# A change to a kernel

A Trainium2 kernel in raw Bass. Each change is traced through the code before it is run; then its result is given, and at the end why.

## The inputs

From the reference program:

~~~python
kernel_name = 'mk_hybrid_d1_jaxref_r8_a1f707'
~~~

The reference program's inputs, by name, type and shape:

~~~text
L0_attn_a_x: float32 [8, 512, 128]
L0_attn_a_Wq: float32 [128, 128]
L0_attn_a_Wk: float32 [128, 128]
L0_attn_a_Wv: float32 [128, 128]
L0_attn_a_g_scale: float32 []
L0_attn_b_Wq: float32 [128, 1024]
L0_attn_b_Wk: float32 [128, 1024]
L0_attn_b_Wv: float32 [128, 1024]
L0_attn_b_Wo: float32 [1024, 128]
L0_attn_b_rel_bias_table: float32 [32, 16]
L0_ffn_w_router: float32 [128, 8]
L0_ffn_w1: float32 [8, 128, 512]
L0_ffn_b1: float32 [8, 512]
L0_ffn_w2: float32 [8, 512, 128]
L0_ffn_b2: float32 [8, 128]
~~~

## The kernel

This version passes the check below. Parts that the changes do not touch are left out, as marked.

~~~python
import math
from contextlib import ExitStack
import numpy as np
import concourse.bass as bass
from concourse import mybir
F32 = mybir.dt.float32
F32R = mybir.dt.float32r
BF16 = mybir.dt.bfloat16
I32 = mybir.dt.int32
ALU = mybir.AluOpType
ACT = mybir.ActivationFunctionType
AX = mybir.AxisListType
P = 128
B, S, D = 8, 512, 128
TB = S // P
NT = B * TB
N_TOK = B * S
HEADS = 16
DA = D // HEADS
VW = 32
DH = 64
PAIRS = HEADS // 2
# ... lines 23 to 25 left out
E_N, TOPK = 8, 2
# ... lines 27 to 36 left out
class Signal:
    BASE = 1
    made = []
    def __init__(self, sem, per, primed=True):
        self.sem, self.per, self.base = sem, per, self.BASE if primed else 0
        if primed:
            Signal.made.append(self)
    def at(self, b, k):
        return self.base + b * self.per + k
# ... lines 46 to 48 left out
def wait(eng, signal, b, k):
    eng.wait_ge(signal.sem, signal.at(b, k))
class Chain:
    def __init__(self, eng, sem):
        self.eng, self.sem, self.n = eng, sem, 0
# ... lines 54 to 61 left out
class NormSignals:
    def __init__(self, sem, tag):
        self.step = Signal(sem(f"ln_step_{tag}"), 2 * TB)
        self.var = Signal(sem(f"ln_var_{tag}"), 1)
        self.rstd = Signal(sem(f"ln_rstd_{tag}"), 1)
        self.ready = Signal(sem(f"xn_ready_{tag}"), TB)
def norm_buffers(sb, tag):
    return dict(stats=sb(f"ln_stats_{tag}", [P, TB, 6]), moments=sb(f"ln_moments_{tag}", [P, TB, 2]),
                var=sb(f"ln_vareps_{tag}", [P, TB]), rstd=sb(f"ln_r_{tag}", [P, TB]))
def norm_pool(nc, pool, g, sig, buf, b):
    wait(pool, sig.var, b, 1)
    nc.gpsimd.tensor_tensor(buf["rstd"][:, :], buf["var"][:, :], g["neg_half"][:, 0:TB],
                            ALU.pow).then_inc(sig.rstd.sem, 1)
class Router:
    STATS, MOMENTS, VAR, ROWS, TURNED = TB, 2 * TB, 2 * TB + 1, 3 * TB + 1, 3 * TB + 2
    TOP, SHIFTED = TURNED + 1, TURNED + 2
    FIRST, SECOND = SHIFTED + 1, SHIFTED + 7
    CHOSEN = SHIFTED + 12
    BEFORE = CHOSEN + 1 + TB
# ... lines 81 to 87 stand in the diff
        def wide(name, *lead):
            return own(name, [P, *lead, TB, E_N])
# ... lines 90 to 96 stand in the diff
        self.oh, self.prod = wide("oh", TOPK), wide("prod", TOPK)
        self.over, self.place = wide("over"), wide("place")
        self.before = own("before", [P, TB + 1, E_N])
        self.rev, self.base = own("rev", [P, E_N]), own("base", [P, E_N])
        self.token_no = own("token_no", [P, NT, 1], I32)
        self.top, self.wm, self.tot, self.rtot = [own(n, [P, TB]) for n in ("top", "wm", "tot", "rtot")]
        self.m, self.addr = own("m", [P, TOPK, TB]), own("addr", [P, TOPK, TB])
        self.slot = own("slot", [P, TOPK, TB], I32)
        self.const, self.w_in = sem(f"r_const{f}"), sem(f"r_w_in{f}")
        self.step = Signal(sem(f"r_step{f}"), self.SLOTS)
        self.pow_done = Signal(sem(f"r_pow{f}"), 1)
        self.turn_ps, self.logit_ps, self.count_ps = [Signal(sem(f"r_{n}{f}"), 1) for n in ("turn", "logits", "counts")]
        self.ex_ready = Signal(sem(f"r_ex{f}"), 1)
        self.copied = Signal(sem(f"r_copied{f}"), 1)
        self.scattered = Signal(sem(f"r_scattered{f}"), 16 * TOPK * TB, primed=False)
        self.rows_free = Signal(sem(f"r_rows_free{f}"), 1)
    def x_tile(self, b, i):
        return self.x[:, (b % self.held) * TB + i, :]
# ... lines 115 to 147 left out
    def copy_turned(self, dve, b, turned):
        wait(dve, self.turn_ps, b, 1)
        self.nc.vector.tensor_copy(self.xT[:, :], turned).then_inc(self.step.sem, 1)
    def shift(self, dve, b, logits):
        V = self.nc.vector
        wait(dve, self.logit_ps, b, 1)
# ... lines 154 to 156 left out
    def pick(self, dve, b, k):
        V, step = self.nc.vector, self.step
        values, at = ((self.ex, self.FIRST), (self.ex2, self.SECOND))[k]
# ... lines 160 to 162 left out
        wait(dve, step, b, at)
        V.tensor_tensor(self.eq[:, :, :], values[:, :, :], self.per_tile(self.m[:, k, :]), ALU.is_equal).then_inc(step.sem, 1)
        wait(dve, step, b, at + 1)
        V.tensor_tensor(self.rank[:, :, :], self.eq[:, :, :], self.per_expert(self.rev[:, :]), ALU.mult).then_inc(step.sem, 1)
        wait(dve, step, b, at + 2)
        V.tensor_reduce(self.wm[:, :], self.rank[:, :, :], AX.X, ALU.max).then_inc(step.sem, 1)
        wait(dve, step, b, at + 3)
        V.tensor_tensor(self.oh[:, k, :, :], self.per_expert(self.rev[:, :]), self.per_tile(self.wm[:, :]),
                        ALU.is_equal).then_inc(step.sem, 1)
        wait(dve, step, b, at + 4)
        if k == 0:
            V.scalar_tensor_tensor(out=self.ex2[:, :, :], in0=self.oh[:, 0, :, :], scalar=-2.0, in1=self.ex[:, :, :],
                                   op0=ALU.mult, op1=ALU.add).then_inc(step.sem, 1)
            wait(dve, step, b, at + 5)
# ... lines 177 to 217 left out
    def turn(self, pe, b, turned, free):
        wait(pe, self.step, b, self.ROWS)
        free()
        for i in range(TB):
            last = self.nc.tensor.transpose(turned[:, i * P:(i + 1) * P], self.rows[:, 0, i, 0:D], self.g["ident"][:, :])
        last.then_inc(self.turn_ps.sem, 1)
    def logits(self, pe, b, out, free):
# ... lines 225 to 227 left out
        for i in range(TB):
            last = self.nc.tensor.matmul(out[:, i * E_N:(i + 1) * E_N], self.xT[:, i * P:(i + 1) * P], self.w[:, :],
                                         start=True, stop=True)
        last.then_inc(self.logit_ps.sem, 1)
# ... lines 232 to 238 left out
    def exps(self, act, b):
        wait(act, self.step, b, self.SHIFTED)
        self.nc.scalar.activation(self.ex[:, :, :], self.shifted[:, :, :], ACT.Exp).then_inc(self.ex_ready.sem, 1)
# ... lines 242 to 261 left out
def setup(nc, g, sem):
    ident, ident_low, upper = g["ident"], g["ones"], g["upper"]
# ... lines 264 to 267 left out
    with ExitStack() as mem:
        onehot = mem.enter_context(nc.sbuf_tensor("bucket_onehot", [BUCKETS, REL], F32))
        table = mem.enter_context(nc.sbuf_tensor("bias_table", [BUCKETS, HEADS], F32))
        rows_ps = mem.enter_context(nc.psum_tensor("bias_rows_ps", [HEADS, REL], F32))
        block = mem.enter_context(nc.Block())
        @block.sync
        def _(sp):
            sp.dma_start(g["x_res"][:, :, :], g["x"].rearrange("b (t p) d -> p (b t) d", p=P)).then_inc(x_loaded, 16)
# ... lines 276 to 291 left out
        def _(pe):
            pe.wait_ge(table_in, 32)
            for q in range(2):
                last = nc.tensor.matmul(rows_ps[:, q * 512:q * 512 + 512], table[:, :],
                                        onehot[:, q * 512:q * 512 + 512], start=True, stop=True)
            last.then_inc(table_ps, 1)
        @block.gpsimd
        def _(pool):
            ch = Chain(pool, const_step)
            ch.step(nc.gpsimd.memset(blank[:, :, :], 0.0))
            ch.link(nc.gpsimd.memset(g["neg_half"][:, :], -0.5))
            nc.gpsimd.iota(blank[:, :, ROW - 1:ROW].bitcast(I32), pattern=[[0, CT], [0, 1]],
                           base=N_TOK, channel_multiplier=0).then_inc(zero_ready, 1)
            ch.step(nc.gpsimd.memset(ident[:, :], 0.0))
            ch.step(nc.gpsimd.memset(g["ones"][:, :], 1.0))
            ch.link(nc.gpsimd.memset(upper[:, :], 1.0))
            ch.step(nc.gpsimd.affine_select(out=ident[:, :], in_=ident[:, :], compare_op=ALU.not_equal,
                                            fill=1.0, base=0, pattern=[[-1, P]], channel_multiplier=1))
            ch.link(nc.gpsimd.affine_select(out=upper[:, :], in_=upper[:, :], compare_op=ALU.is_gt,
                                            fill=0.0, base=0, pattern=[[1, P]], channel_multiplier=-1))
            nc.gpsimd.memset(g["scratch"][:, :], 0.0).then_inc(g["consts_ready"], 1)
def attention_a(nc, g, sem):
    ctx = ExitStack()
    with ctx:
        def sb(name, shape, dt=F32):
            return ctx.enter_context(nc.sbuf_tensor(name, shape, dt))
# ... lines 318 to 324 stand in the diff
        xn_ready = Signal(sem("xn_ready_a"), TB)
        xn = sb("xn_a", [P, TB, D])
        xT = sb("xT_a", [D, S])
        w_raw = sb("w_raw", [P, 3, P])
        w3 = sb("w3", [P, 3 * D])
        squares = sb("squares", [P, TB * 2 * D])
        norms = sb("norms", [P, TB * 2 * HEADS])
        norms_c = sb("norms_c", [P, TB * 2 * HEADS])
        inv_norms = sb("inv_norms", [P, TB * 2 * HEADS])
        newton = sb("newton", [P, TB * 2 * HEADS])
        newton2 = sb("newton2", [P, TB * 2 * HEADS])
        qk_unit = sb("qk_unit", [P, TB, 2 * D])
        parts = sb("parts", [P, 3, 2, S], BF16)
        rest = sb("rest", [P, 2 * S])
        q_stack = sb("q_stack", [P, HEADS, S], BF16)
# ... lines 340 to 351 left out
        o_ps = ps("o_ps", S)
# ... lines 353 to 357 left out
        xT_ps = Signal(sem("xT_ps_a"), 1)
# ... lines 359 to 375 left out
        ROUTE_MORE = dict(turn=23, logits=25, exps=28, counts=31)
        ROUTE_LAST = dict(turn=13, logits=15, exps=18, counts=25)
# ... lines 378 to 387 left out
        def _(sp):
# ... lines 389 to 415 left out
            def store_x(b):
                wait(sp, res_done, b, GROUPS)
                sp.sem_inc(g["passed_sp"], 1)
                sp.dma_start(g["x_mid"].rearrange("(b t p) d -> b p t d", b=B, p=P)[bass.ds(b, 1), :, :, :].rearrange("o p t d -> (o p) t d"),
                             x_res[:, bass.ds(b * TB, TB), :]).then_inc(x_stored, 16)
# ... lines 421 to 490 left out
        def _(act):
# ... lines 492 to 497 left out
            def attend(b, before, more):
                at = ROUTE_MORE if more else ROUTE_LAST
                for c in range(NCH):
# ... lines 501 to 507 left out
                    nc.scalar.activation(probs[q % 2][:, c % 4, :], score_ps[c % 2][:, :], ACT.Exp,
# ... lines 509 to 511 left out
                    if before and c == at["exps"]:
# ... lines 513 to 520 left out
        def _(dve):
# ... lines 522 to 525 left out
            def prepare(b, stage):
                if stage == 0:
                    wait(dve, xT_ps, 0, b)
                    for i in range(TB):
# ... lines 530 to 532 left out
                        nc.vector.tensor_scalar(xn[:, i, :], x_res[:, t, :], mean, scale,
                                                ALU.subtract, ALU.mult).then_inc(xn_ready.sem, 1)
                elif stage == 1:
                    wait(dve, xT_ps, b, 1)
                    nc.vector.tensor_copy(xT[:, :], aux_ps[:, 0:S]).then_inc(xT_ready.sem, 1)
# ... lines 538 to 584 left out
            def statistics(lo, hi, n):
                for t in range(lo, hi):
                    nc.vector.bn_stats(stats[:, t, :], x_res[:, t, :]).then_inc(ln_step, 1)
# ... lines 588 to 592 left out
            def take(b, grp):
                wait(dve, av_done, b, 2 * grp + 2)
                nc.vector.tensor_copy(o_sb[:, :], o_ps[:, :]).then_inc(o_copied.sem, 1)
            def finish(b, grp):
# ... lines 597 to 604 left out
                x_part = x_res[:, bass.ds(b * TB, TB), grp * 4 * DA:(grp + 1) * 4 * DA]
# ... lines 606 to 677 left out
        def _(pe):
            pe.wait_ge(w_in, 48)
            for n in range(3):
                last = nc.tensor.transpose(t_ps[:, n * P:(n + 1) * P], w_raw[:, n, :], g["ident"][:, :])
            last.then_inc(w_ps, 1)
            pe.wait_ge(w_ready, 1)
            def prepare(b, stage):
                if stage == 0:
# ... lines 686 to 689 left out
                    for i in range(TB):
                        last = nc.tensor.transpose(aux_ps[:, i * P:(i + 1) * P], xn[:, i, :], g["ident"][:, :])
                    last.then_inc(xT_ps.sem, 1)
                elif stage == 1:
                    wait(pe, xT_ready, b, 1)
                    for i in range(TB):
                        last = nc.tensor.matmul(aux_ps[:, S + i * D:S + (i + 1) * D], xT[:, i * P:(i + 1) * P],
                                                w3[:, 2 * D:3 * D], start=True, stop=True)
                    last.then_inc(v_ps.sem, 1)
                elif stage == 2:
                    wait(pe, v_staged, b, 1)
                    for i in range(TB):
                        last = nc.tensor.matmul(aux_ps[:, i * 2 * D:(i + 1) * 2 * D], xT[:, i * P:(i + 1) * P],
                                                w3[:, 0:2 * D], start=True, stop=True)
                    last.then_inc(qk_ps.sem, 1)
                else:
                    wait(pe, unit_ready, b, 1)
                    for n in range(2):
                        for i in range(TB):
                            last = nc.tensor.transpose(aux_ps[:, n * S + i * P:n * S + (i + 1) * P],
                                                       qk_unit[:, i, n * D:(n + 1) * D], g["ident"][:, :])
                    last.then_inc(qkT_ps.sem, 1)
            def scores(b, c, before):
# ... lines 713 to 719 left out
                for n in range(2):
                    kt = half * 2 + n
                    last = nc.tensor.matmul(score_ps[c % 2][:, n * S:(n + 1) * S],
                                            k_stack[:, head, kt * P:(kt + 1) * P], q_stack[:, head, :],
                                            start=True, stop=True)
                last.then_inc(s_ready.sem, 1)
            def values(b, q, n):
# ... lines 727 to 732 left out
                for hh in range(4):
                    last = nc.tensor.matmul(o_ps[hh * VW:(hh + 1) * VW, :],
# ... lines 735 to 737 left out
                                            skip_group_check=True)
                if n == 1:
                    last.then_inc(av_done.sem, 1)
            def to_tokens(b, grp):
# ... lines 742 to 746 left out
                for i in range(TB):
                    last = nc.tensor.transpose(t_ps[:, i * P:(i + 1) * P], o_sb[:, i * P:(i + 1) * P],
                                               g["ident"][:, :])
                last.then_inc(oT_ps.sem, 1)
            turned, logits = aux_ps[:, 0:S], aux_ps[:, S:S + TB * E_N]
            counts = aux_ps[:, S + TB * E_N:S + 2 * TB * E_N]
            def attend(b, before, more):
                at = ROUTE_MORE if more else ROUTE_LAST
                for q in range(8):
# ... lines 756 to 759 left out
                    for part in range(4):
# ... lines 761 to 769 left out
                        if before and c == at["turn"]:
                            r.turn(pe, b - 1, turned, lambda: wait(pe, rest_ready, 0, b + 2) if more else None)
                        if before and c == at["logits"]:
                            r.logits(pe, b - 1, logits, lambda: None)
                        if before and c == at["counts"]:
# ... lines 775 to 787 left out
def experts(nc, g, sem, f, target):
    ctx = ExitStack()
    with ctx:
        def sb(name, shape, dt=F32):
            return ctx.enter_context(nc.sbuf_tensor(f"{name}_f{f}", shape, dt))
        def ps(name, cols):
            return ctx.enter_context(nc.psum_tensor(f"{name}_f{f}", [P, cols], F32))
        two = range(2)
# ... lines 796 to 798 left out
        rT = [sb(f"rT{n}", [D, CAP]) for n in two]
        hT = [sb(f"hT{n}", [P, HC, CAP]) for n in two]
        o_b = [sb(f"o_b{n}", [P, CT, D]) for n in two]
# ... lines 802 to 804 left out
        O_ps = [ps(f"O{n}", S) for n in two]
        rT_ps, rT_ready = sem(f"rT_ps{f}"), sem(f"rT_ready{f}")
        h_ps, h_ready = sem(f"h_ps{f}"), sem(f"h_ready{f}")
        o_ps, ob_ready, og_ready, sent = (sem(f"{n}{f}") for n in ("o_ps", "ob_ready", "og_ready", "e_sent"))
# ... lines 809 to 828 left out
        def _(pe):
            def turn(e):
# ... lines 831 to 833 left out
                for c in range(CT):
                    last = nc.tensor.transpose(T_ps[:, c * P:(c + 1) * P], rows[:, e, c, 0:D], g["ident"][:, :])
                last.then_inc(rT_ps, 1)
# ... lines 837 to 845 left out
            for e in range(E_N):
# ... lines 847 to 851 left out
                for c in range(CT):
                    for m in range(HC):
                        last = nc.tensor.matmul(O_ps[e % 2][:, c * D:(c + 1) * D], hT[e % 2][:, m, c * P:(c + 1) * P],
                                                w2[:, e, m, :], start=(m == 0), stop=(m == HC - 1))
                last.then_inc(o_ps, 1)
# ... lines 857 to 859 left out
        def _(act):
            for e in range(E_N):
# ... lines 862 to 865 left out
                if e >= 2:
                    act.wait_ge(o_ps, e - 1)
# ... lines 868 to 872 left out
        def _(dve):
            for e in range(E_N):
                dve.wait_ge(o_ps, e + 1)
# ... lines 876 to 884 left out
        def _(pool):
            for e in range(E_N):
                pool.wait_ge(og_ready, e + 1)
                if e >= 1:
                    pool.wait_ge(sent, 16 * CT * e)
                for c in range(CT):
                    nc.gpsimd.indirect_dma_start(target, bass.IndirectOffsetOnAxis(ap=rows[:, e, c, ROW - 1:ROW].bitcast(I32), axis=0),
                                                 o_g[:, e, c, :], None, bounds_check=N_TOK - 1, oob_is_err=False,
                                                 compute_op=ALU.add).then_inc(sent, 16)
            pool.wait_ge(sent, 16 * CT * E_N)
def attention_b(nc, g, sem):
    ctx = ExitStack()
    with ctx:
        def sb(name, shape, dt=F32):
            return ctx.enter_context(nc.sbuf_tensor(name, shape, dt))
# ... lines 900 to 907 stand in the diff
        xn = sb("xn_b", [P, TB, D])
        xT = sb("xT_b", [D, S])
        wq, wk, wv, wo, bias = (g["wb"][name] for name in ("wq", "wk", "wv", "wo", "bias"))
        v = sb("v_b", [P, TB, HEADS * DH])
        qT = [sb(f"qT{n}", [P, S]) for n in two]
        kT = [sb(f"kT{n}", [P, S]) for n in two]
        tile = [[sb(f"tile{m}{s}", [P, S]) for s in two] for m in range(RING)]
        inv_pad = [sb(f"inv_pad{n}", [P, 32]) for n in two]
        inv_turned = [sb(f"inv_turned{n}", [P, 32]) for n in two]
# ... lines 917 to 925 stand in the diff
        r_ps = ps("r_ps", S)
        o_ps = ps("o_psb", S)
        m_ps = ps("m_ps", S)
# ... lines 929 to 943 stand in the diff
        crossed_sw = [sem(f"crossed_sw{n}") for n in two]
        av_done = Signal(sem("av_done_b"), PAIRS)
        pad_clear = sem("pad_clear")
        inv_ready, inv_done = Signal(sem("inv_ready"), PAIRS), Signal(sem("inv_done"), PAIRS)
        inv_out = Signal(sem("inv_out"), 64 * PAIRS, primed=False)
        inv_in = [sem(f"inv_in{n}") for n in two]
        ctx_ready = Signal(sem("ctx_ready"), PAIRS)
        y_done, res_done = Signal(sem("y_done_b"), 1), Signal(sem("res_done_b"), 1)
        block = ctx.enter_context(nc.Block())
        ND = NS // 2
        LEAD, FIRST, LAST = -3, 4, 20
        X_AT = (-3, 0)
        V_AT = {(-3, 1): 0, (-1, 0): 1, (-1, 1): 2, (1, 0): 3, (3, 0): 4, (5, 0): 5, (7, 0): 6, (9, 0): 7}
        Y_AT = (3 + ND, 1)
        def pair_of(d):
            n = d // 2 + 1
            return n if d % 2 == 0 and 0 <= n < PAIRS else None
        def laps(b, s, more):
            return [(b, s)] + ([(b + 1, s - ND)] if more else [])
        turned, logits, counts = r_ps[:, :], r_ps[:, 0:TB * E_N], r_ps[:, TB * E_N:2 * TB * E_N]
        def tiles(t):
            return t.rearrange("p (t e) -> p t e", e=E_N)
        ROUTE = dict(stats=20, rows=22, turn=(23, 1), copy=23, logits=(25, 1), shift=25,
                     exps=26, pick=27, runs=28, counts=(29, 1), take=29, address=30)
        R_STEPS = range(20, 31)
        def since(eng, signal, b, k):
            if not (isinstance(b, int) and b == 0 and k <= 0):
                wait(eng, signal, b, k)
        def own(s):
            return slice(s * DH, (s + 1) * DH)
        def await_crossing(eng, b, n, done):
            times = (b * PAIRS + n) // 2 + done
            eng.wait_ge(crossed_in[n % 2], CROSS * times)
            eng.wait_ge(crossed_sw[n % 2], CROSS_SW * times)
        def strip_to(n, a, m):
# ... lines 979 to 984 stand in the diff
        def _(sp):
            prime(sp)
            x_mid = g["x_mid"].rearrange("(t p) d -> p t d", p=P)
            def load_x(b):
                if b >= HELD:
                    wait(sp, r.step, b - HELD, r.ROWS)
                    sp.wait_ge(x_out, 16 * (b - HELD + 1))
                    sp.sem_inc(g["passed_sp"], 1)
                sp.dma_start(x_tiles(b), x_mid[:, b * TB:(b + 1) * TB, :]).then_inc(x_in[b % HELD], 16)
            for b in range(HELD):
# ... lines 995 to 1001 stand in the diff
                    for m in range(STRIPS):
                        sp.dma_start(strip_to(n, a, m), strip_from(n, a, m)).then_inc(crossed_in[n % 2], 16)
            def inverse_rows(b, n):
                wait(sp, inv_done, b, n + 1)
                sp.sem_inc(g["passed_sp"], 1)
                row = g["inv_rows"][n]
                for k in range(4):
                    sp.dma_start(row.rearrange("s t (k j) -> (s t) k j", k=4)[:, k, :],
                                 inv_turned[n % 2][32 * k:32 * k + 2 * TB, :]).then_inc(inv_out.sem, 16)
                cross(b, n)
                wait(sp, inv_out, b, 64 * (n + 1))
                sp.sem_inc(g["passed_sp"], 1)
                since(sp, ctx_ready, b, n - 1)
                sp.sem_inc(g["passed_sp"], 1)
                for s in two:
                    sp.dma_start(inv_row[n % 2][own(s), :],
                                 row[s].rearrange("t p -> (t p)").unsqueeze(0).to_broadcast([DH, S])).then_inc(inv_in[n % 2], 16)
# ... lines 1019 to 1023 left out
            def batch(b, before, more):
                for n in range(1, PAIRS):
                    inverse_rows(b, n)
                    if n == 2 and before:
                        store_x(b - 1)
                    if n == 3 and before and b + 2 < B:
                        load_x(b + 2)
                if more:
                    inverse_rows(b + 1, 0)
            inverse_rows(0, 0)
            batch(0, False, True)
            for b in range(1, B - 1):
                batch(b, True, True)
            batch(B - 1, True, False)
            store_x(B - 1)
            sp.wait_ge(x_out, 16 * B)
        @block.gpsimd
        def _(pool):
# ... lines 1042 to 1048 stand in the diff
                    for m in range(STRIPS):
                        pool.dma_start(strip_to(n, a, m), strip_from(n, a, m)).then_inc(crossed_sw[n % 2], 16)
            def batch(b, before, more):
                for n in range(1, PAIRS):
                    cross(b, n)
                    if before and n == 1:
                        r.inverse_std(pool, b - 1)
                    if before and n == 2:
                        r.copy_rows(pool, b - 1)
                    if more and n == 3:
                        norm_pool(nc, pool, g, ln, lnb, b + 1)
                    if before and n == 6:
                        r.scatter(pool, b - 1)
                if before:
                    r.landed(pool, b - 1)
                if more:
# ... lines 1065 to 1077 left out
        def _(pe):
            pe.wait_ge(g["wb"]["loaded"], 16 * (4 + HEADS))
            def rows_T(b):
                wait(pe, ln.ready, b, TB)
                since(pe, qk_ready, b, 0)
                for i in range(TB):
                    last = nc.tensor.transpose(m_ps[:, i * P:(i + 1) * P], xn[:, i, :], g["ident"][:, :])
                last.then_inc(xT_ps.sem, 1)
            def make_v(b, m):
# ... lines 1087 to 1092 left out
                nc.tensor.matmul(m_ps[:, :], xT[:, i * P:(i + 1) * P], wv[:, half * S:(half + 1) * S],
                                 start=True, stop=True).then_inc(v_ps.sem, 1)
            def project(b, n, part):
                if part == 0:
                    wait(pe, v_ready, b, {0: 1, 1: 3, 2: 4, 3: 5, 4: 6, 5: 7, 6: 8, 7: 8}[n])
                    since(pe, qk_ready, b, 2 * n - 1)
                else:
                    since(pe, qk_ready, b, 2 * n)
                    if n == 0 and b >= 2:
                        wait(pe, r.step, b - 2, r.PLACE)
                    if n == 3 and b >= 1:
                        wait(pe, res_done, b - 1, 1)
                    if n in (5, 6) and b >= 1:
                        wait(pe, r.step, b - 1, {5: r.TURNED, 6: r.SHIFTED}[n])
                nc.tensor.matmul((m_ps, r_ps)[part][:, :], (wq, wk)[part][:, n * P:(n + 1) * P], xT[:, :],
                                 start=True, stop=True).then_inc(qk_ps.sem, 1)
            def scores(b, k):
                n, i = k // TB, k % TB
                if i == 0:
                    wait(pe, qk_ready, b, 2 * n + 2)
                since(pe, low_ready, b, 2 * k - 2)
                for s in two:
                    last = nc.tensor.matmul(s_ps[k % 2][s][:, :], qT[n % 2][own(s), i * P:(i + 1) * P],
                                            kT[n % 2][own(s), :], start=True, stop=True)
# ... lines 1117 to 1123 stand in the diff
                last.then_inc(pT_ps.sem, 1)
            def values(b, n):
# ... lines 1126 to 1139 stand in the diff
                wait(pe, ctx_ready, b, PAIRS)
                if b + 1 < B:
                    wait(pe, qk_ready, b + 1, 6)
                else:
                    wait(pe, r.step, b - 1, r.PLACE)
                for i in range(TB):
                    for n in range(PAIRS):
                        last = nc.tensor.matmul(r_ps[:, i * D:(i + 1) * D], ctxT[:, n, i * P:(i + 1) * P], wo[:, n, :],
                                                start=(n == 0), stop=(n == PAIRS - 1))
                last.then_inc(y_done.sem, 1)
            def extra(b, d, part, more):
                if (d, part) == X_AT:
                    rows_T(b)
                elif (d, part) in V_AT:
                    make_v(b, V_AT[d, part])
                elif (d, part) == Y_AT:
                    output(b)
                elif pair_of(d) is not None:
                    project(b, pair_of(d), part)
            def step(b, s, more, routed=None):
                at = laps(b, s, more)
                for part in two:
                    for e, d in at:
                        if 0 <= d < ND:
# ... lines 1164 to 1170 stand in the diff
                    if routed is not None:
                        routing(routed, s + ND, part)
                for e, d in at:
                    if d % 2 == 0 and 0 <= d - 4 < ND:
                        values(e, d // 2 - 2)
            def routing(b, d, part):
                if (d, part) == ROUTE["turn"]:
                    r.turn(pe, b, turned, lambda: wait(pe, qk_ready, b + 1, 10) if b + 1 < B else wait(pe, res_done, b, 1))
                elif (d, part) == ROUTE["logits"]:
                    r.logits(pe, b, logits, lambda: wait(pe, qk_ready, b + 1, 12) if b + 1 < B else None)
                elif (d, part) == ROUTE["counts"]:
                    r.counts(pe, b, counts, lambda: wait(pe, qk_ready, b + 1, 16) if b + 1 < B else None)
            for d in range(LEAD, LAST):
                step(0, d, d >= FIRST)
            for b in range(1, B - 1):
                for d in range(FIRST, LAST):
# ... lines 1187 to 1189 left out
            for d in R_STEPS:
                for part in two:
                    routing(B - 1, d, part)
        @block.scalar
        def _(act):
            def copy_xT(b):
                since(act, qk_ps, b, 0)
                wait(act, xT_ps, b, 1)
                nc.scalar.activation(xT[:, :], m_ps[:, :], ACT.Copy).then_inc(xT_ready.sem, 1)
            def copy_v(b, m):
                i, half = m % TB, m // TB
                if i == 0:
                    since(act, av_done, b, -PAIRS // 2 if half == 0 else 0)
                wait(act, v_ps, b, m + 1)
                nc.scalar.activation(v[:, i, half * S:(half + 1) * S], m_ps[:, :], ACT.Copy).then_inc(v_ready.sem, 1)
            def copy_qk(b, n, part):
                if part == 0:
                    since(act, s_ready, b, 4 * n - 4)
                wait(act, qk_ps, b, 2 * n + part + 1)
                nc.scalar.activation((qT, kT)[part][n % 2][:, :], (m_ps, r_ps)[part][:, :], ACT.Copy,
# ... lines 1210 to 1219 stand in the diff
                if i == 0 and s == 0:
                    since(act, inv_ready, b, n - 1)
                wait(act, low_ready, b, 2 * k + s + 1)
                nc.scalar.activation(tile[k % RING][s][:, :], tile[k % RING][s][:, :], ACT.Exp,
                                     bias=low[n % 2][:, s, i:i + 1], scale=-1.0,
                                     accum_out=sums[n % 2][:, s, i:i + 1]).then_inc(p_ready.sem, 1)
            def extra(b, d, part):
                if (d, part) == X_AT:
                    copy_xT(b)
                elif (d, part) in V_AT:
                    copy_v(b, V_AT[d, part])
                elif pair_of(d) is not None:
                    copy_qk(b, pair_of(d), part)
            def step(b, s, more, routed=None):
# ... lines 1234 to 1240 stand in the diff
                            if 0 <= d < ND:
                                exps(e, 2 * d, 0)
                    for e, d in at:
                        extra(e, d, part)
                    if part == 0:
                        continue
                    for e, d in at:
                        if 0 <= d < ND:
                            exps(e, 2 * d, 1)
                            exps(e, 2 * d + 1, 0)
                            exps(e, 2 * d + 1, 1)
                if routed is not None and s + ND == ROUTE["exps"]:
                    r.exps(act, routed)
            for d in range(LEAD, LAST):
                step(0, d, d >= FIRST)
            for b in range(1, B - 1):
                for d in range(FIRST, LAST):
                    step(b, d, True, b - 1)
            for d in range(FIRST, LAST):
                step(B - 1, d, False, B - 2)
            r.exps(act, B - 1)
        @block.vector
        def _(dve):
            def norm_stats(b):
                dve.wait_ge(x_in[b % HELD], 16 * (b // HELD + 1))
                for i in range(TB):
                    nc.vector.bn_stats(lnb["stats"][:, i, :], x_tiles(b)[:, i, :]).then_inc(ln.step.sem, 1)
            def norm_moments(b):
                wait(dve, ln.step, b, TB)
                dve.sem_inc(g["passed"], 1)
                for i in range(TB):
                    nc.vector.bn_aggr(lnb["moments"][:, i, :], lnb["stats"][:, i, :]).then_inc(ln.step.sem, 1)
                wait(dve, ln.step, b, 2 * TB)
# ... lines 1274 to 1287 stand in the diff
                nc.vector.tensor_tensor_reduce(out=tile[k % RING][s][:, :], in0=s_ps[k % 2][s][:, :],
                                               in1=bias[:, h, off:off + S], scale=1.0, scalar=3.0e38,
                                               op0=ALU.add, op1=ALU.min,
                                               accum_out=low[n % 2][:, s, i:i + 1]).then_inc(low_ready.sem, 1)
            def block(b, k):
                n, i = k // TB, k % TB
# ... lines 1294 to 1300 stand in the diff
                wait(dve, inv_ready, b, n + 1)
                nc.vector.transpose(inv_turned[n % 2][:, :], inv_pad[n % 2][:, :]).then_inc(inv_done.sem, 1)
            def finish(b, n):
                dve.wait_ge(inv_in[n % 2], 32 * ((b * PAIRS + n) // 2 + 1))
                if n == 0:
                    wait(dve, y_done, 0, b)
                wait(dve, av_done, b, n + 1)
                nc.vector.tensor_tensor(ctxT[:, n, :], o_ps[:, :], inv_row[n % 2][:, :], ALU.mult).then_inc(ctx_ready.sem, 1)
            def residual(b):
                wait(dve, y_done, b, 1)
                x_b = x_tiles(b)
                nc.vector.tensor_tensor(x_b, x_b, r_ps[:, :].rearrange("p (t d) -> p t d", d=D), ALU.add).then_inc(res_done.sem, 1)
            def routing(b, d):
                if d == ROUTE["stats"]:
                    wait(dve, res_done, b, 1)
                    r.norm_stats(dve, b)
                    r.norm_moments(dve, b)
# ... lines 1318 to 1323 stand in the diff
                if d == ROUTE["pick"]:
                    for k in range(TOPK):
                        r.pick(dve, b, k)
                if d == ROUTE["runs"]:
                    r.run_counts(dve, b)
                    r.weigh(dve, b)
                if d == ROUTE["take"]:
                    r.take_counts(dve, b, tiles(counts))
                if d == ROUTE["address"]:
                    r.address(dve, b)
            def step(b, s, more, routed=None):
                at = laps(b, s, more)
                for e, d in at:
                    if 5 <= d < 5 + ND and d % 2 == 1:
                        finish(e, (d - 5) // 2)
                for part in two:
                    for e, d in at:
                        if 0 <= d < ND:
                            for s_ in two:
                                lowest(e, 2 * d + part, s_)
                    for e, d in at:
                        if 0 <= d - 1 < ND:
                            block(e, 2 * (d - 1) + part)
                    for e, d in at:
                        if part == 0 and 2 <= d < 2 + ND and d % 2 == 0:
                            invert(e, d // 2 - 1)
                for e, d in at:
# ... lines 1351 to 1357 left out
                if routed is not None:
                    routing(routed, s + ND)
# ... lines 1360 to 1376 left out
def build(nc, g):
    ctx = ExitStack()
    with ctx:
        def sem(name):
            return ctx.enter_context(nc.semaphore(name))
        def sb(name, shape, dt=F32):
            return ctx.enter_context(nc.sbuf_tensor(name, shape, dt))
        g["ident"] = sb("ident", [P, P])
# ... lines 1385 to 1397 left out
        g["inv_rows"] = nc.dram_tensor("inv_rows", (PAIRS, 2, TB, P), F32, kind="Internal").ap()
        g["slots"] = [nc.dram_tensor(f"slots{f}", (N_SLOT, ROW), F32, kind="Internal").ap() for f in range(2)]
        g["x_mid"] = nc.dram_tensor("x_mid", (N_TOK, D), F32, kind="Internal").ap()
        with ExitStack() as early:
            g["x_res"] = early.enter_context(nc.sbuf_tensor("x_res", [P, NT, D], F32))
            g["blank"] = early.enter_context(nc.sbuf_tensor("blank_rows", [P, CT, ROW], F32))
            g["rows"] = early.enter_context(nc.sbuf_tensor("bias_rows", [HEADS, REL], F32))
            setup(nc, g, sem)
            attention_a(nc, g, sem)
        with ExitStack() as late:
            def hold(name, shape):
                return late.enter_context(nc.sbuf_tensor(name, shape, F32))
            g["wb"] = dict(wq=hold("wq", [D, HEADS * DH]), wk=hold("wk", [D, HEADS * DH]), wv=hold("wv", [D, HEADS * DH]),
                           wo=hold("wo", [P, PAIRS, D]), bias=hold("bias", [P, HEADS, WREL]), loaded=sem("wb_in"))
# ... lines 1412 to 1444 left out
~~~

## The check

Each version is built for the chip and then run in the instruction-level simulator with its race detector on. The run must end, and the outputs must be finite and agree with the reference within bounds. A version can fail by a data race, a semaphore race, a deadlock, NaN or inf, wrong values, a read of memory that it has not written, or a refusal by the build. The simulator fills memory that was never written with NaN and refuses most reads of bytes that still belong to an earlier tile.

## Change 1, to the kernel above

~~~diff
--- before.py
+++ after.py
@@ -81,7 +81,7 @@
     GATES, TOKENS = BEFORE + 3, BEFORE + 4
     OVER, PLACE = BEFORE + 5, BEFORE + 6
     SLOTS = BEFORE + 10
-    def __init__(self, nc, g, sb, sem, f, x, held):
+    def __init__(self, nc, g, sb, sem, f, x, held, xT):
         self.nc, self.g, self.f, self.x, self.held = nc, g, f, x, held
         def own(name, shape, dt=F32):
             return sb(f"{name}_r{f}", shape, dt)
@@ -90,7 +90,7 @@
         self.stats, self.moments = own("ln_stats", [P, TB, 6]), own("ln_moments", [P, TB, 2])
         self.var, self.rstd = own("ln_vareps", [P, TB]), own("ln_r", [P, TB])
         self.rows = own("rows", [P, TOPK, TB, ROW])
-        self.xT = own("xT", [D, S])
+        self.xT = xT
         self.w = own("w_router", [D, E_N])
         self.shifted, self.ex, self.ex2, self.eq, self.rank, self.chosen = [
             wide(n) for n in ("shifted", "ex", "ex2", "eq", "rank", "chosen")]
@@ -318,7 +318,7 @@
         def ps(name, cols):
             return ctx.enter_context(nc.psum_tensor(name, [P, cols], F32))
         x_res = g["x_res"]
-        r = Router(nc, g, sb, sem, 0, x_res, B)
+        r = Router(nc, g, sb, sem, 0, x_res, B, sb("xT_r0", [D, S]))
         stats, moments = sb("ln_stats_a", [P, NT, 6]), sb("ln_moments_a", [P, NT, 2])
         var, rstd = sb("ln_vareps_a", [P, NT]), sb("ln_r_a", [P, NT])
         ln_step, ln_var, ln_rstd = sem("ln_step_a"), sem("ln_var_a"), sem("ln_rstd_a")
@@ -900,8 +900,9 @@
         def ps(name, cols):
             return ctx.enter_context(nc.psum_tensor(name, [P, cols], F32))
         two = range(2)
-        HELD, RING, BLK = 3, 4, 32
+        HELD, RING, BLK = 3, 3, 32
         STRIPS = P // BLK
+        WIDTH = TB + TB // 2
         ln = NormSignals(sem, "b")
         lnb = norm_buffers(sb, "b")
         x_ring = sb("x_ring", [P, HELD * TB, D])
@@ -917,9 +918,9 @@
         low = [sb(f"low{n}", [P, 2, TB]) for n in two]
         sums = [sb(f"sums{n}", [P, 2, TB]) for n in two]
         inv_row = [sb(f"inv_row{n}", [P, S]) for n in two]
-        pT = [sb(f"pT{n}", [P, TB, S]) for n in two]
-        blocks = [sb(f"blocks{n}", [P, STRIPS, TB, TB, BLK]) for n in two]
-        crossed = [sb(f"crossed{n}", [P, STRIPS, TB, TB, BLK]) for n in two]
+        pT = [sb(f"pT{n}", [P, TB, TB // 2, P]) for n in two]
+        blocks = [sb(f"blocks{n}", [P, STRIPS, TB, WIDTH, BLK]) for n in two]
+        crossed = [sb(f"crossed{n}", [P, STRIPS, TB, WIDTH, BLK]) for n in two]
         ctxT = sb("ctxT", [P, PAIRS, S])
         s_ps = [[ps(f"s_ps{m}{s}", S) for s in two] for m in two]
         p_ps = ps("p_ps", S)
@@ -929,15 +930,15 @@
         NS = PAIRS * TB
         x_in = [sem(f"x_in{n}") for n in range(HELD)]
         x_out = sem("x_out")
-        r = Router(nc, g, sb, sem, 1, x_ring, HELD)
+        r = Router(nc, g, sb, sem, 1, x_ring, HELD, xn[:, :, :].rearrange("p t d -> p (t d)"))
         xT_ps, xT_ready = Signal(sem("xT_ps_b"), 1), Signal(sem("xT_ready_b"), 1)
         v_ps, v_ready = Signal(sem("v_ps_b"), 2 * TB), Signal(sem("v_ready_b"), 2 * TB)
         qk_ps, qk_ready = Signal(sem("qk_ps_b"), 2 * PAIRS), Signal(sem("qk_ready_b"), 2 * PAIRS)
         s_ready = Signal(sem("s_ready_b"), NS)
         low_ready = Signal(sem("low_ready"), 2 * NS)
         p_ready = Signal(sem("p_ready_b"), 2 * NS)
-        pT_ps, pT_ready = Signal(sem("pT_ps"), NS), Signal(sem("pT_ready"), NS)
-        blocked = Signal(sem("blocked"), NS)
+        pT_ps, pT_ready = Signal(sem("pT_ps"), NS // 2), Signal(sem("pT_ready"), NS // 2)
+        blocked = Signal(sem("blocked"), PAIRS * WIDTH)
         crossed_in = [sem(f"crossed_in{n}") for n in two]
         SPLIT = STRIPS // 2
         CROSS, CROSS_SW = 16 * STRIPS * SPLIT, 16 * STRIPS * (STRIPS - SPLIT)
@@ -979,6 +980,8 @@
             return crossed[n % 2][m * BLK:(m + 1) * BLK, a, :, :, :].rearrange("p c i j -> p (c i j)")
         def strip_from(n, a, m):
             return blocks[n % 2][a * BLK:(a + 1) * BLK, m, :, :, :].rearrange("p c i j -> p (c i j)")
+        def even_tiles(t, odd):
+            return t[own(0), :].rearrange("p (i o q) -> p i o q", o=2, q=P)[:, :, odd, :]
         def x_tiles(b):
             return x_ring[:, (b % HELD) * TB:(b % HELD + 1) * TB, :]
         @block.sync
@@ -995,7 +998,7 @@
                 load_x(b)
             r.load(sp)
             def cross(b, n):
-                wait(sp, blocked, b, TB * (n + 1))
+                wait(sp, blocked, b, WIDTH * (n + 1))
                 since(sp, av_done, b, n - 1)
                 sp.sem_inc(g["passed_sp"], 1)
                 for a in range(SPLIT):
@@ -1042,7 +1045,7 @@
             for n in two:
                 nc.gpsimd.memset(inv_pad[n][:, :], 0.0).then_inc(pad_clear, 1)
             def cross(b, n):
-                wait(pool, blocked, b, TB * (n + 1))
+                wait(pool, blocked, b, WIDTH * (n + 1))
                 since(pool, av_done, b, n - 1)
                 pool.sem_inc(g["passed_pool"], 1)
                 for a in range(SPLIT, STRIPS):
@@ -1117,7 +1120,7 @@
                 last.then_inc(s_ready.sem, 1)
             def turn(b, k):
                 wait(pe, p_ready, b, 2 * k + 1)
-                since(pe, pT_ready, b, k)
+                since(pe, pT_ready, b, k // 2)
                 for kt in range(TB):
                     last = nc.tensor.transpose(p_ps[:, kt * P:(kt + 1) * P],
                                                tile[k % RING][0][:, kt * P:(kt + 1) * P], g["ident"][:, :])
@@ -1126,14 +1129,15 @@
                 since(pe, ctx_ready, b, n)
                 if n % TB == 0:
                     wait(pe, v_ready, b, n + TB)
-                wait(pe, pT_ready, b, TB * (n + 1))
+                wait(pe, pT_ready, b, TB // 2 * (n + 1))
                 await_crossing(pe, b, n, 1)
                 for kt in range(TB):
-                    moved = (pT[n % 2][:, kt, :].rearrange("p (i a j) -> p i a j", i=TB, j=BLK),
-                             crossed[n % 2][:, :, kt, :, :].rearrange("p a i j -> p i a j"))
-                    for s in two:
+                    carried = crossed[n % 2][:, :, kt, :, :].rearrange("p a i j -> p i a j")
+                    for s, part, out in ((1, carried[:, 0:TB, :, :], o_ps[own(1), :]),
+                                         (0, carried[:, TB:WIDTH, :, :], even_tiles(o_ps, 0)),
+                                         (0, pT[n % 2][:, kt, :, :], even_tiles(o_ps, 1))):
                         h = 2 * n + s
-                        last = nc.tensor.matmul(o_ps[own(s), :], v[:, kt, h * DH:(h + 1) * DH], moved[s],
+                        last = nc.tensor.matmul(out, v[:, kt, h * DH:(h + 1) * DH], part,
                                                 start=(kt == 0), stop=(kt == TB - 1), skip_group_check=True)
                 last.then_inc(av_done.sem, 1)
             def output(b):
@@ -1164,7 +1168,7 @@
                             scores(e, 2 * d + part)
                 for part in two:
                     for e, d in at:
-                        if 0 <= d - 1 < ND:
+                        if 0 <= d - 1 < ND and part == 1:
                             turn(e, 2 * (d - 1) + part)
                     for e, d in at:
                         extra(e, d, part, more)
@@ -1210,10 +1214,10 @@
                                      scale=(-1.0 / math.sqrt(DH), 1.0)[part]).then_inc(qk_ready.sem, 1)
             def copy_pT(b, k):
                 n, i = k // TB, k % TB
-                if i == 0:
+                if i == 1:
                     since(act, av_done, b, n - 1)
-                wait(act, pT_ps, b, k + 1)
-                nc.scalar.activation(pT[n % 2][:, :, i * P:(i + 1) * P], p_ps[:, :].rearrange("p (c q) -> p c q", c=TB),
+                wait(act, pT_ps, b, k // 2 + 1)
+                nc.scalar.activation(pT[n % 2][:, :, i // 2, :], p_ps[:, :].rearrange("p (c q) -> p c q", c=TB),
                                      ACT.Copy).then_inc(pT_ready.sem, 1)
             def exps(b, k, s):
                 n, i = k // TB, k % TB
@@ -1234,7 +1238,7 @@
                 at = laps(b, s, more)
                 for part in two:
                     for e, d in at:
-                        if 0 <= d - 1 < ND:
+                        if 0 <= d - 1 < ND and part == 1:
                             copy_pT(e, 2 * (d - 1) + part)
                     if part == 0:
                         for e, d in at:
@@ -1274,14 +1278,22 @@
                 nc.vector.tensor_scalar_add(lnb["var"][:, :], lnb["moments"][:, :, 1], LN_EPS).then_inc(ln.var.sem, 1)
             def norm_rows(b):
                 wait(dve, xT_ps, 0, b)
+                if b >= 2:
+                    wait(dve, r.logit_ps, b - 2, 1)
                 wait(dve, ln.rstd, b, 1)
                 for i in range(TB):
                     nc.vector.tensor_scalar(xn[:, i, :], x_tiles(b)[:, i, :], lnb["moments"][:, i, 0:1],
                                             lnb["rstd"][:, i:i + 1], ALU.subtract, ALU.mult).then_inc(ln.ready.sem, 1)
+            def freed(b, k, s):
+                n, i = k // TB, k % TB
+                if s == 0 and i % 2 == 1:
+                    since(dve, pT_ps, b, k // 2 + 1)
+                else:
+                    since(dve, blocked, b, WIDTH * n + (0, 2, 3, 5)[i] + (1 + s if i % 2 == 0 else 1))
             def lowest(b, k, s):
                 n, i = k // TB, k % TB
                 h, off = 2 * n + s, (TB - 1 - i) * P
-                since(dve, (pT_ps, blocked)[s], b, k - RING + 1)
+                freed(b, k - RING, s)
                 if s == 0:
                     wait(dve, s_ready, b, k + 1)
                 dve.sem_inc(g["passed"], 1)
@@ -1294,7 +1306,10 @@
                 if i == 0 and b * PAIRS + n >= 2:
                     await_crossing(dve, b, n, 0)
                 wait(dve, p_ready, b, 2 * k + 2)
-                nc.vector.transpose(blocks[n % 2][:, :, :, i, :].rearrange("p m c j -> p c m j"), tile[k % RING][1][:, :]).then_inc(blocked.sem, 1)
+                for s, at in ((0, TB + i // 2), (1, i)):
+                    if s == 1 or i % 2 == 0:
+                        nc.vector.transpose(blocks[n % 2][:, :, :, at, :].rearrange("p m c j -> p c m j"),
+                                            tile[k % RING][s][:, :]).then_inc(blocked.sem, 1)
             def invert(b, n):
                 wait(dve, p_ready, b, 8 * n + 8)
                 nc.vector.reciprocal(inv_pad[n % 2][:, 0:2 * TB], sums[n % 2][:, :, :].rearrange("p s t -> p (s t)")).then_inc(inv_ready.sem, 1)
@@ -1318,6 +1333,7 @@
                 if d == ROUTE["rows"]:
                     r.norm_rows(dve, b)
                 if d == ROUTE["copy"]:
+                    wait(dve, xT_ps, min(b + 1, B - 1), 1)
                     r.copy_turned(dve, b, turned)
                 if d == ROUTE["shift"]:
                     r.shift(dve, b, tiles(logits))
~~~

### Trace

1. The diff, hunk by hunk.
 - `Router.__init__` gains `xT`; `self.xT` is passed in. Attention a passes `sb("xT_r0", [D, S])`; attention b passes `xn` flattened to [128, 512].
 - `RING` goes from 4 to 3 (`tile`); `WIDTH = TB + TB // 2` is 6.
 - `pT` is [P, 4, 2, 128]; `blocks` and `crossed` go from 4 to 6 tiles wide.
 - `pT_ps` and `pT_ready` count 16 per batch, `blocked` 48.
 - `even_tiles` is a view of partitions 0-63 of a PSUM tensor.
 - Both `cross` functions wait for `WIDTH * (n + 1)`.
 - `turn` and `copy_pT` run only for odd k, with halved counts.
 - `values` makes three matmuls per kt into `o_ps`.
 - DVE `norm_rows` waits `r.logit_ps`; `freed` replaces the ring wait; `block` transposes s=0 of even tiles too; `ROUTE["copy"]` waits `xT_ps`.

2. Space. Per partition in attention b: router xT -2048 bytes, `tile` -4096, `pT` -8192, `blocks` and `crossed` +4 x 4096 = +16384. The net is +2048 bytes. The total cannot be formed because many allocations are left out, so nothing follows from this.

3. Does sharing `xn` with the router race? `xn` is written by `norm_rows(b)` and read by `rows_T(b)`, which increments `xT_ps`. Routing of b runs during lap b+1, and `copy_turned(b)` overwrites `xn` after `wait(dve, xT_ps, min(b + 1, B - 1), 1)`, so `rows_T(b+1)` has finished reading. For b = 7 the wait is on batch 7, already normed. `norm_rows(b)` next overwrites what `logits(b-2)` reads, and waits `r.logit_ps, b - 2, 1`, whose increment sits on the last logits matmul. `norm_rows(1)` precedes every routing. Each overwrite is fenced. `xn` is F32 and D = P, so the shape [128, 512] matches.

4. Can that new wait block the vector queue? PE issues `logits(b-2)` in lap b-1 at s = 9, part 1 (s + 16 = 25). `norm_rows(b)` must come after `norm_pool`, which follows Pool's `cross(b-1, 3)`, needing block k=15 of DVE step 8. Its exact place is left out; `X_AT = (-3, 0)` consumes it at s = 13. For a place at steps 9 to 13, PE step 9 needs `qk_ready` 12 (project n=5 at step 8), `low_ready` 36 from DVE step 8 and the copy from step 7. No cycle appears among the printed lines for those places.

5. Are `freed`'s counts right? Blocked increments within a pair: i=0 gives s=0, s=1 (1, 2); i=1 gives 3; i=2 gives 4, 5; i=3 gives 6. The table (0, 2, 3, 5) plus `1 + s` for even i or 1 for odd i gives exactly these. First trips: k=0 frees k=-3, so n=-1, i=1; s=0 asks `pT_ps` -1, s=1 asks blocked -6+2+1 = -3; `since` skips both at b=0. At b=1, k=0, the s=0 wait is 16-1 = 15 turns of batch 0, and tile 29 is the fifteenth odd tile. Middle: k=10 frees 7 (n=1, i=3): `pT_ps` 4, blocked 6+5+1 = 12. Last: k=31 frees 28 (n=7, i=0): blocked 43 for s=0, 44 for s=1. All match.

6. Does the three-slot ring deadlock? In DVE step d, `lowest(2d)` frees tile 2d-3, whose `block` ran in step d-1 part 1. `lowest(2d+1)` frees 2d-2, whose `block` ran in step d part 0, ahead of it in the queue. For s=0, `lowest(2d)` needs turn 2d-3 from PE step d-1 part 1. That turn needs ACT exps of step d-2, and the `scores` before it need `low_ready` up to tile 2d-3, from DVE step d-2. PE's part 0 extras of step d-1 now precede the turn that `lowest(2d)` needs; `project` part 0 waits only on ACT copies (`v_ready`, `qk_ready`), not on DVE step d. Across laps, `lowest(b+1, 1)` at s=16 frees tile 30, blocked earlier in that same step. No cycle is found.

7. `pT` path. `turn(k)` waits `pT_ready` k//2: k=1 gives 0, k=3 gives 1, k=31 gives 15, so the single `p_ps` bank is copied before reuse. `copy_pT` waits `pT_ps` k//2 + 1 and, at i=1 (now the first write of a pair), `av_done` n-1, protecting the buffer of pair n-2. It writes slots 0 and 1 for i = 1 and 3, and `values` waits `TB // 2 * (n + 1)`. Every element that is read is written.

8. `block` and the crossing. `at` = 4 or 5 for i = 0 or 2, and 0 to 3 for s=1. All six are covered by the wait for 6(n+1) before the strips leave. Strip count and DMA increments are unchanged, so `CROSS` and `CROSS_SW` still fit. Reuse of `blocks` is guarded by `await_crossing(dve, b, n, 0)` at i=0, before the first of the two transposes.

9. Operands of `values`. `carried[:, 4:6]` is 2x4x32 = 256 columns and `even_tiles(o_ps, 0)` is 64 x 2 x 128 = 256 columns, columns 0-127 and 256-383. `pT[:, kt]` is 256 columns into 128-255 and 384-511. Counts agree, the output stays in one bank and its runs are contiguous. Tile order matches as well: i=0, 2 even and i=1, 3 odd.

10. Do the accumulation groups in `o_ps` keep apart? Before, s=0 had one group on partitions 0-63 and s=1 one on 64-127, in different quadrants. Now s=0 has two groups, both on partitions 0-63 of the same 2 KiB bank, interleaved over kt, each with `start=(kt == 0)`. The Trainium skill's PSUM page says a first matmul of a group clears the written-bits of the whole bank in every quadrant it writes, not merely of its own columns, and that a second such start makes the other group's next matmul overwrite.
 Trip kt=0: the s=1 matmul touches quadrants 2 and 3 only. The even matmul clears quadrants 0 and 1, writes E0, and sets the bits of even-tile columns. The odd matmul, also `start=True`, clears quadrants 0 and 1 again, including the even columns' bits, writes O0, and sets odd-column bits. E0's data remains with its bits clear.
 Trip kt=1: the even matmul has start False, finds its bits clear, overwrites E0 with E1 and sets the bits. Odd adds: O0+O1.
 Trips kt=2, 3: even becomes E1+E2+E3; odd becomes the full sum.

11. Is the lost term restored or refused anywhere? `skip_group_check=True` asks for no group check. `finish` multiplies `o_ps` by `inv_row`, the reciprocal of `sums` over all 512 keys, so the even-tile rows of every even head lack keys 0-127 out of 512 while the denominator includes them. The data is finite and initialised. This happens for all 8 pairs of all 8 batches and enters `ctxT`, the output projection, the residual and the second router's choice of experts.

12. Weighing. Waits, ring counts, sharing of `xn` and shapes close by steps 3 to 9, with the placement in step 4 and the space total resting on lines left out. The certain fault, on any schedule because PE writes land in issue order, is step 10: the second start in the bank drops the kt=0 term of the even tiles. The forecast is finite but wrong output; the remaining doubt is whether about a quarter of the context of those rows stays within the bounds.

Verdict before the run: it gives wrong values (chance of passing: 8 in 100).

### Result

The version failed with a data race.

~~~text
RaceCondition: Single-core race (core 0)
WRITE(tile01) without proper synchronization with prior op WRITE(tile01) which is Activation instruction #423, but this WRITE is only synchronized with Activation instructions through #420.
Prior Instruction I-11772 : ACT Activation wait:S[low_ready]>=63 out=[dt.float32@tile01_set:[[512, 128], [1, 512]], dt.float32@sums1_set+6:[[8, 128], [1, 1]]] in=[dt.float32@tile01_set:[[512, 128], [1, 512]], dt.float32@low1_set+6:[[8, 128], [1, 1]], -1, 0] func=ActivationFunctionType.Exp  update:S[p_ready_b]++1
Current Instruction I-13840 : DVE TENSOR_TENSOR_REDUCE_ADD_MIN out=[dt.float32@tile01_set:[[512, 128], [1, 512]], dt.float32@low0_set+4:[[8, 128], [1, 1]]] in=[dt.float32@s_ps01_set:[[512, 128], [1, 512]], dt.float32@bias_set+1280:[[14336, 128], [1, 512]], 300000000000000000000000000000000000000, 1] isa_opcode=174 verify=True op_name=TENSOR_TENSOR_REDUCE_ADD_MIN rd1_en=True subdim=0 shape=CustomDveShape.TTSS imm2=0.0 row=1 perf_max=0 stateful=False 
~~~

## Trying a fix

The prior write is `exps`: `low_ready` 63 = 1 + 2*30 + 1 + 1, so batch 0, k=30, s=1, in `tile[0][1]`. The current write is `lowest`: bias column 1280 = 896 + 384 means h=1, i=0, so k=0, in batch 1. The change set `RING` to 3, yet `k % RING` restarts each batch and NS = 32 is no multiple of 3. Tile 0 thus takes tile 30's slot, while `freed` waits for tile 29, `blocked` 46 with the base. The repair must make every index continuous over batches, as `freed` already counts: `(b * NS + k) % RING` in `turn`, `exps`, `lowest` and `block`. Waiting longer instead would stall the ring. Step 10's separate fault in `values` is mended too, by finishing each group before the next starts.

~~~diff
--- before.py
+++ after.py
@@ -1124,5 +1124,5 @@
                 for kt in range(TB):
                     last = nc.tensor.transpose(p_ps[:, kt * P:(kt + 1) * P],
-                                               tile[k % RING][0][:, kt * P:(kt + 1) * P], g["ident"][:, :])
+                                               tile[(b * NS + k) % RING][0][:, kt * P:(kt + 1) * P], g["ident"][:, :])
                 last.then_inc(pT_ps.sem, 1)
             def values(b, n):
@@ -1132,9 +1132,9 @@
                 wait(pe, pT_ready, b, TB // 2 * (n + 1))
                 await_crossing(pe, b, n, 1)
-                for kt in range(TB):
+                for group, kt in [(group, kt) for group in range(3) for kt in range(TB)]:
                     carried = crossed[n % 2][:, :, kt, :, :].rearrange("p a i j -> p i a j")
                     for s, part, out in ((1, carried[:, 0:TB, :, :], o_ps[own(1), :]),
                                          (0, carried[:, TB:WIDTH, :, :], even_tiles(o_ps, 0)),
-                                         (0, pT[n % 2][:, kt, :, :], even_tiles(o_ps, 1))):
+                                         (0, pT[n % 2][:, kt, :, :], even_tiles(o_ps, 1)))[group:group + 1]:
                         h = 2 * n + s
                         last = nc.tensor.matmul(out, v[:, kt, h * DH:(h + 1) * DH], part,
@@ -1225,5 +1225,5 @@
                     since(act, inv_ready, b, n - 1)
                 wait(act, low_ready, b, 2 * k + s + 1)
-                nc.scalar.activation(tile[k % RING][s][:, :], tile[k % RING][s][:, :], ACT.Exp,
+                nc.scalar.activation(tile[(b * NS + k) % RING][s][:, :], tile[(b * NS + k) % RING][s][:, :], ACT.Exp,
                                      bias=low[n % 2][:, s, i:i + 1], scale=-1.0,
                                      accum_out=sums[n % 2][:, s, i:i + 1]).then_inc(p_ready.sem, 1)
@@ -1298,5 +1298,5 @@
                     wait(dve, s_ready, b, k + 1)
                 dve.sem_inc(g["passed"], 1)
-                nc.vector.tensor_tensor_reduce(out=tile[k % RING][s][:, :], in0=s_ps[k % 2][s][:, :],
+                nc.vector.tensor_tensor_reduce(out=tile[(b * NS + k) % RING][s][:, :], in0=s_ps[k % 2][s][:, :],
                                                in1=bias[:, h, off:off + S], scale=1.0, scalar=3.0e38,
                                                op0=ALU.add, op1=ALU.min,
@@ -1310,5 +1310,5 @@
                     if s == 1 or i % 2 == 0:
                         nc.vector.transpose(blocks[n % 2][:, :, :, at, :].rearrange("p m c j -> p c m j"),
-                                            tile[k % RING][s][:, :]).then_inc(blocked.sem, 1)
+                                            tile[(b * NS + k) % RING][s][:, :]).then_inc(blocked.sem, 1)
             def invert(b, n):
                 wait(dve, p_ready, b, 8 * n + 8)
~~~

Tile 0 of batch 1 now takes slot 2, last held by tile 29, exactly the tile that `freed` waits for; later batches follow likewise. In `values` the odd group's start clears written-bits only after the even sum is complete, and the data stays. Counts and space are unchanged, and `av_done` still sits on the last matmul. The remaining risk is a deadlock or race through left-out lines in later laps; a pass is more likely than not. Chance of passing: 80 in 100.

The patched version passed the check.

The run confirms the patched version as a whole; it was not run on a chip. The ring hunks cure the race and add no wait, keeping `RING` at 3, so no part of the change is given up. The `values` hunk only reorders matmuls. No run tested either alone: the ring rests on the race message and the count, and step 10's fault never showed in a run, since the race came first.

## Why change 1 failed

The rule comes from the code: here the wait in `freed` must cover the last use by the slot's last occupant. `freed` names the tile `RING` places back. With an index that restarts in every batch, that is enough for every tile over the seam only when `RING` divides `NS`. In the passing kernel `RING` was 4, which divides 32.

A chip would be harmed: in DVE's step 16, part 0, `lowest` of batch 1 tile 0 is issued before `block` of tile 30, so scores would replace probabilities not yet transposed. This was not run.

The trace in hindsight. Step 5 went wrong. Its counts for tile k-3 are right, but "All match" assumed that this tile was the slot's previous user. It even took b=1, k=0 and named tile 29, yet never computed 29 % 3 = 2 against 0 % 3 = 0. Step 6 repeated this: "`lowest(b+1, 1)` at s=16 frees tile 30", though slot 1 then held tile 31 (31 % 3 = 1), whose `block` comes later in that step. `NS = PAIRS * TB`, `RING` and `tile[k % RING]` were all printed.

Step 10's fault rests on the PSUM skill page and still stands for the failing version; the run stopped at the race, so its effect was not run. The patched version lacks it: `values` takes all four kt of one group before the next group starts. Step 12 was wrong to say that ring counts close, which rested on step 5, and to forecast finite but wrong output as the failure.

To carry over. When a ring's depth changes and its index restarts each outer trip, check that the depth divides the trip's count; otherwise compute, at the first tiles of the second trip, which tile last held the slot and whether the wait covers that tile's last use.
